# A change to a kernel

A Trainium2 kernel in raw Bass. Each change is traced through the code before it is run; then its result is given, and at the end why.

## The inputs

From the reference program:

~~~python
kernel_name = 'mk_dlrm_tower_d1_rec_r8_9a555a'
~~~

The reference program's inputs, by name, type and shape:

~~~text
r_dense_x: float32 [512, 128]
ids: int32 [512, 26]
tbl_0: float32 [125000, 128]
tbl_1: float32 [1000, 128]
tbl_2: float32 [12500, 128]
tbl_3: float32 [12500, 128]
tbl_4: float32 [1250, 128]
tbl_5: float32 [1000, 128]
tbl_6: float32 [1250, 128]
tbl_7: float32 [12500, 128]
tbl_8: float32 [1000, 128]
tbl_9: float32 [1000, 128]
tbl_10: float32 [1000, 128]
tbl_11: float32 [1250, 128]
tbl_12: float32 [1000, 128]
tbl_13: float32 [1000, 128]
tbl_14: float32 [1000, 128]
tbl_15: float32 [12500, 128]
tbl_16: float32 [1000, 128]
tbl_17: float32 [12500, 128]
tbl_18: float32 [1250, 128]
tbl_19: float32 [1000, 128]
tbl_20: float32 [1250, 128]
tbl_21: float32 [12500, 128]
tbl_22: float32 [12500, 128]
tbl_23: float32 [1250, 128]
tbl_24: float32 [1250, 128]
tbl_25: float32 [1000, 128]
W_top1: float32 [479, 512]
b_top1: float32 [512]
W_top2: float32 [512, 256]
b_top2: float32 [256]
W_top3: float32 [256, 1]
~~~

## The kernel

This version passes the check below.

~~~python
from contextlib import ExitStack
import concourse.bass as bass
from concourse import mybir
P = 128
B = 512
D = 128
NTAB = 26
F = NTAB + 1
DENSE = NTAB
PAIRS = F * (F - 1) // 2
N1, N2 = 512, 256
TILES = B // P
S = 32
SLOTS = P // S
FJ = F - 1
GW = SLOTS * FJ
GM = (SLOTS - 1) * S + FJ
QB = 4
GB = S // QB
BANK = 512
ZC = 3
ZK = PAIRS // ZC
C1, C2 = N1 // P, N2 // P
LOOKUP = [1, 5, 8, 9, 10, 12, 13, 14]
NL = len(LOOKUP)
EARLY = 3
FULL = NL - 1
LATER_T = 2
VOC = 1000
VC = 8
VK = VOC // VC
VM = VK // 16 * 16
ACHUNKS = [2] * (FULL - 1) + [3, 2]
ABEFORE = [sum(ACHUNKS[:_k]) for _k in range(NL + 1)]
VD = 3
RAW = 3
WARM = (4, 15)
ROWB = 3
GATHER = [f for f in range(NTAB) if f not in LOOKUP[:FULL]]
NGA = len(GATHER)
GROUPS = [([DENSE] + GATHER)[_n:min(_n + 4, NGA)] for _n in range(0, NGA, 4)]
GROUPS += [GATHER[-1:]]
NG = len(GROUPS)
def group_of(t, g):
    return [f for f in GROUPS[g] if t < LATER_T or f not in LOOKUP]
def first_tile(k):
    return 0 if k < FULL else LATER_T
AFTER_TABLE = [[] if _k == 0 else [_k - 1] for _k in range(FULL)] + [[]]
BEFORE = sum(AFTER_TABLE, [])[-1] + 1
LATER = list(range(BEFORE, 2 * NG))
LATER_BANKS = [GB * (_k + 1) // (len(LATER) + 1) for _k in range(len(LATER))]
assert NG <= BEFORE
AHEAD = 2
def features_up_to(c):
    return next(n for n in range(F) if n * (2 * F - n - 1) // 2 >= (c + 1) * ZK)
APACK = features_up_to(0)
APACK_MORE = 4
PPACK = 6
DPACK = F - 1 - APACK - APACK_MORE - PPACK
def runs(group):
    out = []
    for k, f in enumerate(group):
        if out and out[-1][1] + out[-1][2] == f:
            out[-1][2] += 1
        else:
            out.append([k, f, 1])
    return out
def build(nc, dense, ids, tables, W1, b1, W2, b2, W3, y):
    fp32 = mybir.dt.float32
    fp32r = mybir.dt.float32r
    u32 = mybir.dt.uint32
    i32 = mybir.dt.int32
    ALU = mybir.AluOpType
    ACT = mybir.ActivationFunctionType
    with ExitStack() as ctx:
        def sb(name, shape, dt=fp32):
            return ctx.enter_context(nc.sbuf_tensor(name, shape, dt))
        def ps(name, shape):
            return ctx.enter_context(nc.psum_tensor(name, shape, fp32))
        def sem(name):
            return ctx.enter_context(nc.semaphore(name))
        ids_sb = sb("ids_sb", [P, TILES, NTAB], i32)
        ids_r = sb("ids_r", [P, TILES, NTAB], fp32r)
        idsT = sb("idsT", [NTAB, B], fp32r)
        rows = sb("rows", [P, ROWB, NGA, D])
        dense_sb = sb("dense_sb", [P, TILES, D])
        ident = sb("ident", [P, P])
        ident_r = sb("ident_r", [P, P], fp32r)
        vnr_i = sb("vnr_i", [P, VC], i32)
        vnr = sb("vnr", [P, VC])
        table_raw = sb("table_raw", [VK, RAW, VC, D])
        table_hi = sb("table_hi", [VK, 2, VC, D], fp32r)
        table_lo = sb("table_lo", [VK, 2, VC, D], fp32r)
        onehot = sb("onehot", [VK, 2, VC, B], fp32r)
        featT = sb("featT", [P, TILES, S, SLOTS, S])
        denseT = sb("denseT", [P, TILES, P])
        gram = sb("gram", [P, 2, FJ, S])
        gramT = sb("gramT", [P, FJ, S])
        away = sb("away", [VK, ACHUNKS[FULL - 1] + ACHUNKS[NL - 1], B])
        z = sb("z", [P, 2, PAIRS])
        zT = sb("zT", [ZK, ZC, 2, P])
        w1z = sb("w1z", [ZK, ZC, N1])
        w1d = sb("w1d", [D, N1])
        w2 = sb("w2", [P, C1, N2])
        w3 = sb("w3", [P, C2])
        b1c = sb("b1c", [P, C1])
        b2c = sb("b2c", [P, C2])
        h1T = sb("h1T", [P, 2, C1, P])
        h2T = sb("h2T", [P, 2, C2, P])
        y_row = sb("y_row", [1, P, TILES])
        ps_tp = [ps(f"ps_tp{i}", [P, 4, P]) for i in range(2)]
        ps_gram = [ps(f"ps_gram{i}", [P, BANK]) for i in range(2)]
        ps_z = ps("ps_z", [P, BANK // P, P])
        ps_h1 = [ps(f"ps_h1{i}", [P, TILES, P]) for i in range(2)]
        last_z = [ps_tp[0][0:ZK, 0, :], ps_z[0:ZK, 1, :], ps_gram[0][0:ZK, 0:P]]
        ps_h2 = [ps("ps_h2", [P, BANK // P, P])] * (TILES - 1) + [ps_tp[1]]
        table_bank = [ps_gram[k % 2] for k in range(FULL)] + [ps_h2[0][:, :, :].rearrange("d t p -> d (t p)")]
        ids_in = sem("ids_in")
        dense_in = sem("dense_in")
        w1_in = sem("w1_in")
        w2_in = sem("w2_in")
        small_in = sem("small_in")
        raw_in = [sem(f"raw_in_{i}") for i in range(RAW)]
        ident_zero = sem("ident_zero")
        ident_ready = sem("ident_ready")
        vnr_ready = sem("vnr_ready")
        rows_in = [[sem(f"rows_in_{t}_{g}") for g in range(NG)] for t in range(TILES)]
        pad_ready = sem("pad_ready")
        rim_ready = sem("rim_ready")
        consts_ready = sem("consts_ready")
        hi_done = sem("hi_done")
        lo_done = sem("lo_done")
        ids_bc = sem("ids_bc")
        idsT_done = sem("idsT_done")
        idsT_ready = sem("idsT_ready")
        onehot_dve = sem("onehot_dve")
        away_done = sem("away_done")
        warm_done = sem("warm_done")
        onehot_act = sem("onehot_act")
        table_done = sem("table_done")
        table_used = sem("table_used")
        group_done = sem("group_done")
        group_used = sem("group_used")
        gram_done = sem("gram_done")
        gram_act = sem("gram_act")
        gram_dve = sem("gram_dve")
        gramT_done = sem("gramT_done")
        z_done = sem("z_done")
        z_pool = sem("z_pool")
        z_act = sem("z_act")
        ztp_done = sem("ztp_done")
        zT_done = sem("zT_done")
        ztp_last = sem("ztp_last")
        zT_first = sem("zT_first")
        h1_done = sem("h1_done")
        h1_relu = sem("h1_relu")
        h2_done = sem("h2_done")
        h2_relu = sem("h2_relu")
        y_done = sem("y_done")
        y_copied = sem("y_copied")
        y_out = sem("y_out")
        block = ctx.enter_context(nc.Block())
        @block.sync
        def _(sp):
            def load_table(k):
                src = tables[LOOKUP[k]].rearrange("(k c) d -> k c d", c=VC)
                if k >= RAW:
                    sp.wait_ge(hi_done, k - RAW + 1)
                    sp.wait_ge(lo_done, k - RAW + 1)
                sp.dma_start(table_raw[0:VM, k % RAW], src[0:VM]).then_inc(raw_in[k % RAW], 16)
                sp.dma_start(table_raw[VM:VK, k % RAW], src[VM:VK]).then_inc(raw_in[k % RAW], 16)
            sp.dma_start(ids_sb[:, :, :], ids.rearrange("(p t) f -> p t f", t=TILES)).then_inc(ids_in, 16)
            for k in range(RAW):
                load_table(k)
            sp.dma_start(dense_sb[:, :, :], dense.rearrange("(p t) d -> p t d", t=TILES)).then_inc(dense_in, 16)
            for k in range(RAW, NL):
                load_table(k)
            sp.dma_start(w1z[:, :, :], W1[0:PAIRS, :].rearrange("(c k) n -> k c n", c=ZC)).then_inc(w1_in, 16)
            sp.dma_start(w1d[:, :], W1[PAIRS:PAIRS + D, :]).then_inc(w1_in, 16)
            sp.dma_start(w2[:, :, :], W2.rearrange("(c p) n -> p c n", p=P)).then_inc(w2_in, 16)
            with nc.allow_non_contiguous_dma(reason="three short vectors laid along the partitions"):
                sp.dma_start(b1c[:, :], b1.rearrange("(c p) -> p c", p=P)).then_inc(small_in, 16)
                sp.dma_start(b2c[:, :], b2.rearrange("(c p) -> p c", p=P)).then_inc(small_in, 16)
                sp.dma_start(w3[:, :], W3.rearrange("(c p) o -> p (c o)", p=P)).then_inc(small_in, 16)
            sp.wait_ge(y_copied, TILES)
            sp.dma_start(y.rearrange("(a b) o -> a (b o)", a=1), y_row[:, :, :].rearrange("a p t -> a (p t)")
                         ).then_inc(y_out, 16)
            sp.wait_ge(y_out, 16)
        @block.gpsimd
        def _(pool):
            nc.gpsimd.memset(ident[:, :], 0.0).then_inc(ident_zero, 1)
            nc.gpsimd.iota(vnr_i[:, :], pattern=[[1, VC]], base=0, channel_multiplier=VC).then_inc(vnr_ready, 1)
            pool.wait_ge(ident_zero, 1)
            nc.gpsimd.affine_select(out=ident[:, :], in_=ident[:, :], compare_op=ALU.not_equal, fill=1.0,
                                    base=0, pattern=[[-1, P]], channel_multiplier=1).then_inc(ident_ready, 1)
            pool.wait_ge(ident_ready, 1)
            nc.gpsimd.memset(gram[P - S:P, :, :, :], 0.0).then_inc(rim_ready, 1)
            pool.wait_ge(ids_in, 16)
            group_nr = {f: g for g, group in enumerate(GROUPS) for f in group}
            for t in range(TILES):
                if t >= ROWB:
                    pool.wait_ge(group_done, NG * (t - ROWB + 1))
                for n, f in enumerate(GATHER):
                    if f not in group_of(t, group_nr[f]):
                        continue
                    pool.indirect_dma_start(
                        out=rows[:, t % ROWB, n, :], out_offset=None, in_=tables[f],
                        in_offset=bass.IndirectOffsetOnAxis(ap=ids_sb[:, t, f:f + 1].bitcast(u32), axis=0),
                    ).then_inc(rows_in[t][group_nr[f]], 16)
            t = TILES - 1
            pool.wait_ge(gramT_done, 2 * (t + 1))
            pool.wait_ge(ztp_done, t - 1)
            for j in range(F - 1 - PPACK, F - 1):
                at = j * (2 * F - j - 1) // 2
                nc.gpsimd.tensor_copy(z[:, t % 2, at:at + F - 1 - j], gramT[:, j, j:FJ]).then_inc(z_pool, 1)
        @block.tensor
        def _(pe):
            def keep_busy(count):
                for _ in range(count):
                    nc.tensor.matmul(ps_z[:, :, :], ident_r[:, :],
                                     ident_r[:, :].rearrange("k (o p) -> k o p", o=1).broadcast_to([P, BANK // P, P]),
                                     start=True, stop=True)
            def broadcast_ids(k):
                f = LOOKUP[k]
                t = first_tile(k)
                if k < EARLY:
                    for t in range(TILES):
                        last = nc.tensor.matmul(ps_h1[k % 2][:, t, :], ids_r[:, t, f:f + 1].broadcast_to([P, P]),
                                                ident_r[:, :], start=True, stop=True)
                else:
                    pe.wait_ge(idsT_ready, 1)
                    last = nc.tensor.matmul(ps_h1[k % 2][0:VK, t:TILES, :].rearrange("k t p -> k (t p)"),
                                            ident_r[0:NTAB, f:f + 1].broadcast_to([NTAB, VK]), idsT[:, t * P:B],
                                            start=True, stop=True)
                last.then_inc(ids_bc, 1)
            def lookup(k):
                if 2 <= k < FULL:
                    pe.wait_ge(table_used, k - 1)
                at = first_tile(k) * P
                pe.wait_ge(hi_done, k + 1)
                pe.wait_ge(lo_done, k + 1)
                for c in range(VC):
                    if c in (0, VD):
                        pe.wait_ge(onehot_dve, 2 * k + c // VD + 1)
                    if c == VD and k + 2 < NL:
                        pe.wait_ge(away_done, ABEFORE[max(k, 1) + 1])
                        broadcast_ids(k + 2)
                    if c >= VC - ACHUNKS[k]:
                        pe.wait_ge(onehot_act, ABEFORE[k + 1] - VC + c + 1)
                    for part in (table_hi, table_lo):
                        last = nc.tensor.matmul(table_bank[k][:, at:B], part[:, k % 2, c, :], onehot[:, k % 2, c, at:B],
                                                start=c == 0 and part is table_hi,
                                                stop=c == VC - 1 and part is table_lo)
                last.then_inc(table_done, 1)
            def transpose_group(n):
                t, g = n // NG, n % NG
                if n >= 2:
                    pe.wait_ge(group_used, n - 1)
                pe.wait_ge(rows_in[t][g], 16 * len([f for f in group_of(t, g) if f != DENSE]))
                for k, f in enumerate(group_of(t, g)):
                    if f == DENSE and t == 0:
                        pe.wait_ge(dense_in, 16)
                    src = dense_sb[:, t, :] if f == DENSE else rows[:, t % ROWB, GATHER.index(f), :]
                    last = nc.tensor.transpose(ps_tp[n % 2][:, k, :], src, ident[:, :])
                last.then_inc(group_done, 1)
            def gram_banks(t, banks):
                if banks[0] == 0:
                    pe.wait_ge(group_used, NG * (t + 1))
                    pe.wait_ge(table_used, FULL if t < LATER_T else NL)
                    if t == 0:
                        pe.wait_ge(pad_ready, 2)
                for g in banks:
                    n = t * GB + g
                    if n >= 2:
                        pe.wait_ge(gram_act, n - 1)
                        pe.wait_ge(gram_dve, n - 1)
                    for k in range(QB):
                        q = g * QB + k
                        last = nc.tensor.matmul(ps_gram[n % 2][0:GM, k * GW:(k + 1) * GW],
                                                featT[:, t, q, :, :].rearrange("d s f -> d (s f)")[:, 1:1 + GM],
                                                featT[:, t, q, :, 0:FJ], start=True, stop=True)
                    last.then_inc(gram_done, 1)
            def transpose_z(t):
                pe.wait_ge(z_done, (F - 1) * (t + 1))
                if t >= 1:
                    pe.wait_ge(zT_done, t)
                for c in range(ZC):
                    last = nc.tensor.transpose(ps_z[0:ZK, c, :], z[:, t % 2, c * ZK:(c + 1) * ZK], ident[:, :])
                last.then_inc(ztp_done, 1)
            def transpose_last_z(c):
                t = TILES - 1
                pe.wait_ge(z_act, APACK if c == 0 else APACK + APACK_MORE)
                if c >= 1:
                    packed = features_up_to(c) - APACK - APACK_MORE
                    pe.wait_ge(z_done, (F - 1) * t + min(packed, DPACK))
                    pe.wait_ge(zT_done, t)
                if c == ZC - 1:
                    pe.wait_ge(z_pool, PPACK)
                nc.tensor.transpose(last_z[c], z[:, t % 2, c * ZK:(c + 1) * ZK], ident[:, :]).then_inc(ztp_last, 1)
            def layer1_last_pairs(c):
                t = TILES - 1
                if c == 0:
                    pe.wait_ge(zT_first, 1)
                else:
                    pe.wait_ge(zT_done, t + c)
                for half in range(2):
                    for n in range(C1 // 2):
                        m = slice((half * C1 // 2 + n) * P, (half * C1 // 2 + n + 1) * P)
                        last = nc.tensor.matmul(ps_h1[half][:, n, :], w1z[:, c, m], zT[:, c, t % 2, :],
                                                start=False, stop=n == C1 // 2 - 1 and c == ZC - 1)
                    if c == ZC - 1:
                        last.then_inc(h1_done, 1)
            def layer1_dense(t, half):
                if t == 0:
                    pe.wait_ge(w1_in, 32)
                else:
                    pe.wait_ge(h1_relu, C1 * (t - 1) + C1 // 2 * (half + 1))
                for n in range(C1 // 2):
                    m = slice((half * C1 // 2 + n) * P, (half * C1 // 2 + n + 1) * P)
                    nc.tensor.matmul(ps_h1[half][:, n, :], w1d[:, m], denseT[:, t, :], start=n == 0, stop=False)
            def layer1(t, half):
                layer1_dense(t, half)
                pe.wait_ge(zT_done, t + 1)
                for n in range(C1 // 2):
                    m = slice((half * C1 // 2 + n) * P, (half * C1 // 2 + n + 1) * P)
                    for c in range(ZC):
                        last = nc.tensor.matmul(ps_h1[half][:, n, :], w1z[:, c, m], zT[:, c, t % 2, :],
                                                start=False, stop=n == C1 // 2 - 1 and c == ZC - 1)
                last.then_inc(h1_done, 1)
            def layer2(t, chunks=range(C1)):
                if t == 0:
                    pe.wait_ge(w2_in, 16)
                elif t < TILES - 1 and chunks[0] == 0:
                    pe.wait_ge(y_copied, t)
                for c in chunks:
                    pe.wait_ge(h1_relu, C1 * t + c + 1)
                    for n in range(C2):
                        last = nc.tensor.matmul(ps_h2[t][:, n, :], w2[:, c, n * P:(n + 1) * P], h1T[:, t % 2, c, :],
                                                start=c == 0 and n == 0, stop=c == C1 - 1 and n == C2 - 1)
                if chunks[-1] == C1 - 1:
                    last.then_inc(h2_done, 1)
            def layer3(t):
                pe.wait_ge(h2_relu, C2 * (t + 1))
                if t == 0:
                    pe.wait_ge(small_in, 48)
                for c in range(C2):
                    last = nc.tensor.matmul(ps_h2[t][0:1, C2, :], w3[:, c:c + 1], h2T[:, t % 2, c, :],
                                            start=c == 0, stop=c == C2 - 1)
                last.then_inc(y_done, 1)
            pe.wait_ge(consts_ready, 2)
            keep_busy(WARM[0])
            pe.wait_ge(consts_ready, 3)
            broadcast_ids(0)
            broadcast_ids(1)
            for t in range(TILES):
                last = nc.tensor.matmul(ps_h2[0][0:NTAB, t, :], ids_r[:, t, :], ident_r[:, :], start=True, stop=True)
            last.then_inc(idsT_done, 1)
            keep_busy(WARM[1])
            pe.wait_ge(ident_ready, 1)
            for k in range(NL):
                lookup(k)
                for n in AFTER_TABLE[k]:
                    transpose_group(n)
            at = 0
            for bank, n in zip(LATER_BANKS, LATER):
                gram_banks(0, range(at, bank))
                transpose_group(n)
                at = bank
            gram_banks(0, range(at, GB))
            gram_banks(1, range(0, 4))
            transpose_group(2 * NG)
            gram_banks(1, range(4, GB))
            transpose_z(0)
            transpose_group(2 * NG + 1)
            for t in range(2, TILES):
                for half in range(2):
                    layer1(t - 2, half)
                transpose_group(NG * t + AHEAD)
                transpose_z(t - 1)
                if t < TILES - 1:
                    transpose_group(NG * t + AHEAD + 1)
                    transpose_group(NG * t + AHEAD + 2)
                    layer2(t - 2, range(0, 2))
                    transpose_group(NG * t + NG - 1)
                    layer2(t - 2, range(2, C1))
                else:
                    layer2(t - 2)
                    layer1(t - 1, 0)
                    transpose_group(NG * t + AHEAD + 1)
                    layer3(t - 2)
                    layer1(t - 1, 1)
                    transpose_group(NG * t + AHEAD + 2)
                    transpose_group(NG * t + NG - 1)
                    layer2(t - 1, range(0, 2))
                gram_banks(t, range(0, 4))
                if t < TILES - 1:
                    layer3(t - 2)
                    transpose_group(NG * (t + 1))
                gram_banks(t, range(4, GB))
                if t < TILES - 1:
                    transpose_group(NG * (t + 1) + 1)
            t = TILES - 1
            for half in range(2):
                layer1_dense(t, half)
            layer2(t - 1, range(2, C1))
            transpose_last_z(0)
            transpose_last_z(1)
            layer1_last_pairs(0)
            transpose_last_z(2)
            layer1_last_pairs(1)
            layer1_last_pairs(2)
            layer2(t)
            layer3(t - 1)
            layer3(t)
        @block.scalar
        def _(act):
            def split_hi(k):
                act.wait_ge(raw_in[k % RAW], 32 * (k // RAW + 1))
                if k >= 2:
                    act.wait_ge(table_done, k - 1)
                nc.scalar.copy(table_hi[:, k % 2], table_raw[:, k % RAW]).then_inc(hi_done, 1)
            def away_at(k):
                return 0 if k % 2 == (FULL - 1) % 2 else ACHUNKS[FULL - 1]
            def write_away(k):
                act.wait_ge(ids_bc, k + 1)
                if k == 0:
                    act.wait_ge(onehot_dve, 2)
                if k >= 2:
                    act.wait_ge(onehot_act, ABEFORE[k - 1])
                t = first_tile(k)
                for a in range(ACHUNKS[k]):
                    c = VC - ACHUNKS[k] + a
                    nc.scalar.activation(away[:, away_at(k) + a, t * P:B],
                                         ps_h1[k % 2][0:VK, t:TILES, :].rearrange("k t p -> k (t p)"),
                                         ACT.Abs, scale=-1.0, bias=vnr[0:VK, c:c + 1]
                                         ).then_inc(away_done, 1)
            def write_onehot(k):
                if k >= 2:
                    act.wait_ge(table_done, k - 1)
                for a in range(ACHUNKS[k]):
                    act.wait_ge(away_done, ABEFORE[2] if k == 0 else ABEFORE[k] + a + 1)
                    at = first_tile(k) * P
                    nc.scalar.activation(onehot[:, k % 2, VC - ACHUNKS[k] + a, at:B], away[:, away_at(k) + a, at:B], ACT.Relu,
                                         scale=-1.0, bias=1.0).then_inc(onehot_act, 1)
            def copy_table(k):
                f = LOOKUP[k]
                act.wait_ge(table_done, k + 1)
                t = first_tile(k)
                nc.scalar.copy(featT[:, t:TILES, :, :, f].rearrange("d t q s -> d t s q"),
                               table_bank[k][:, t * P:B].rearrange("d (t s q) -> d t s q", s=SLOTS, q=S)
                               ).then_inc(table_used, 1)
            def copy_group(n):
                t, g = n // NG, n % NG
                act.wait_ge(group_done, n + 1)
                if DENSE in GROUPS[g]:
                    nc.scalar.copy(denseT[:, t, :], ps_tp[n % 2][:, GROUPS[g].index(DENSE), :])
                for k, f, m in runs(group_of(t, g)):
                    last = nc.scalar.copy(featT[:, t, :, :, f:f + m].rearrange("d q s f -> d f s q"),
                                          ps_tp[n % 2][:, k:k + m, :].rearrange("d f (s q) -> d f s q", q=S))
                last.then_inc(group_used, 1)
            def copy_gram(t, banks):
                if t >= 2:
                    act.wait_ge(gramT_done, 2 * (t - 1))
                for g in banks:
                    n = t * GB + g
                    act.wait_ge(gram_done, n + 1)
                    for s in (0, 1):
                        src = ps_gram[n % 2][s * S:(s + 1) * S, 0:QB * GW].rearrange(
                            "i (q s j) -> i s j q", q=QB, s=SLOTS)[:, s]
                        last = nc.scalar.copy(gram[s * S:(s + 1) * S, t % 2, :, g * QB:(g + 1) * QB], src)
                    last.then_inc(gram_act, 1)
            def pack_pairs(t, features):
                act.wait_ge(gramT_done, 2 * t + (1 if features[0] == 0 else 2))
                act.wait_ge(ztp_done, t - 1)
                for j in features:
                    at = j * (2 * F - j - 1) // 2
                    nc.scalar.copy(z[:, t % 2, at:at + F - 1 - j], gramT[:, j, j:FJ]).then_inc(z_act, 1)
            def relu1(t, half):
                if t == 0:
                    act.wait_ge(small_in, 48)
                act.wait_ge(h1_done, 2 * t + half + 1)
                for n in range(half * C1 // 2, (half + 1) * C1 // 2):
                    nc.scalar.activation(h1T[:, t % 2, n, :], ps_h1[n // 2][:, n % 2, :], ACT.Relu,
                                         bias=b1c[:, n:n + 1]).then_inc(h1_relu, 1)
            def relu2(t):
                act.wait_ge(h2_done, t + 1)
                for n in range(C2):
                    nc.scalar.activation(h2T[:, t % 2, n, :], ps_h2[t][:, n, :], ACT.Relu,
                                         bias=b2c[:, n:n + 1]).then_inc(h2_relu, 1)
            act.wait_ge(consts_ready, 1)
            nc.scalar.activation(away[:, 0, 0:VC], vnr[0:VK, :], ACT.Abs).then_inc(warm_done, 1)
            act.wait_ge(warm_done, 1)
            act.wait_ge(pad_ready, 1)
            nc.scalar.copy(featT[:, TILES // 2:TILES, :, 0:SLOTS - 1, F:S],
                           featT[:, 0:TILES // 2, :, 0:SLOTS - 1, F:S]).then_inc(pad_ready, 1)
            act.wait_ge(consts_ready, 3)
            split_hi(0)
            write_away(1)
            split_hi(1)
            write_away(0)
            write_onehot(0)
            for k in range(1, NL):
                write_onehot(k)
                if k == 1:
                    act.wait_ge(idsT_done, 1)
                    nc.scalar.copy(idsT[:, :], ps_h2[0][0:NTAB, :, :].rearrange("f t p -> f (t p)")
                                   ).then_inc(idsT_ready, 1)
                if k + 1 < NL:
                    write_away(k + 1)
                    split_hi(k + 1)
                copy_table(k - 1)
                for n in AFTER_TABLE[k - 1]:
                    copy_group(n)
            copy_table(NL - 1)
            for n in AFTER_TABLE[NL - 1]:
                copy_group(n)
            at = 0
            for bank, n in zip(LATER_BANKS, LATER):
                copy_gram(0, range(at, bank))
                copy_group(n)
                at = bank
            copy_gram(0, range(at, GB))
            copy_gram(1, range(0, 4))
            copy_group(2 * NG)
            copy_gram(1, range(4, GB))
            copy_group(2 * NG + 1)
            for t in range(2, TILES):
                for half in range(2):
                    relu1(t - 2, half)
                copy_group(NG * t + AHEAD)
                if t == TILES - 1:
                    relu2(t - 2)
                    relu1(t - 1, 0)
                copy_group(NG * t + AHEAD + 1)
                if t == TILES - 1:
                    relu1(t - 1, 1)
                for g in range(AHEAD + 2, NG):
                    copy_group(NG * t + g)
                if t < TILES - 1:
                    relu2(t - 2)
                copy_gram(t, range(0, 4))
                if t < TILES - 1:
                    copy_group(NG * (t + 1))
                copy_gram(t, range(4, GB))
                if t < TILES - 1:
                    copy_group(NG * (t + 1) + 1)
            t = TILES - 1
            pack_pairs(t, range(APACK))
            pack_pairs(t, range(APACK, APACK + APACK_MORE))
            act.wait_ge(ztp_last, 1)
            act.wait_ge(h1_done, 2 * (t - 1))
            nc.scalar.copy(zT[:, 0, t % 2, :], last_z[0]).then_inc(zT_first, 1)
            relu2(t - 1)
            relu1(t, 0)
            relu1(t, 1)
            relu2(t)
        @block.vector
        def _(dve):
            def split_lo(k):
                dve.wait_ge(hi_done, k + 1)
                if k >= 2:
                    dve.wait_ge(table_done, k - 1)
                nc.vector.tensor_tensor(table_lo[:, k % 2], table_raw[:, k % RAW], table_hi[:, k % 2].bitcast(fp32),
                                        ALU.subtract).then_inc(lo_done, 1)
            def write_onehot(k, starts):
                if k == 0:
                    dve.wait_ge(ids_bc, 1)
                else:
                    dve.wait_ge(away_done, ABEFORE[k + 1] if k >= 2 else ACHUNKS[1])
                if k >= 2:
                    dve.wait_ge(table_done, k - 1)
                t = first_tile(k)
                for c in starts:
                    end = VD if c == 0 else VC - ACHUNKS[k]
                    part = [VK, end - c, B - t * P]
                    nc.vector.tensor_tensor(
                        onehot[:, k % 2, c:end, t * P:B],
                        ps_h1[k % 2][0:VK, t:TILES, :].rearrange("k t (o p) -> k o (t p)", o=1).broadcast_to(part),
                        vnr[0:VK, c:end].rearrange("k (c o) -> k c o", o=1).broadcast_to(part),
                        ALU.is_equal).then_inc(onehot_dve, 1)
            def copy_gram(t, banks):
                for g in banks:
                    n = t * GB + g
                    dve.wait_ge(gram_done, n + 1)
                    if g == 0 and t >= 2:
                        dve.wait_ge(gramT_done, 2 * (t - 1))
                    if n == 0:
                        dve.wait_ge(rim_ready, 1)
                    for s in (2, 3):
                        rows_of = slice(s * S, min((s + 1) * S, GM))
                        src = ps_gram[n % 2][rows_of, 0:QB * GW].rearrange(
                            "i (q s j) -> i s j q", q=QB, s=SLOTS)[:, s]
                        last = nc.vector.tensor_copy(gram[rows_of, t % 2, :, g * QB:(g + 1) * QB], src)
                    last.then_inc(gram_dve, 1)
            def transpose_gram(t, part):
                low, high = (0, APACK) if part == 0 else (APACK, FJ)
                dve.wait_ge(gram_act, (t + 1) * GB)
                dve.wait_ge(gram_dve, (t + 1) * GB)
                if t >= 1:
                    dve.wait_ge(z_done, (F - 1) * t)
                nc.vector.transpose(gramT[:, low:high, :].rearrange("b j i -> b (j i)"),
                                    gram[:, t % 2, low:high, :].rearrange("p j q -> p (j q)")).then_inc(gramT_done, 1)
            def pack_pairs(t, features):
                dve.wait_ge(gramT_done, 2 * (t + 1))
                if t >= 2:
                    dve.wait_ge(ztp_done, t - 1)
                for j in features:
                    at = j * (2 * F - j - 1) // 2
                    nc.vector.tensor_copy(z[:, t % 2, at:at + F - 1 - j], gramT[:, j, j:FJ]).then_inc(z_done, 1)
            def copy_zT(t):
                dve.wait_ge(ztp_done, t + 1)
                if t >= 2:
                    dve.wait_ge(h1_done, 2 * (t - 1))
                nc.vector.tensor_copy(zT[:, :, t % 2, :], ps_z[0:ZK, 0:ZC, :]).then_inc(zT_done, 1)
            def copy_last_zT(c):
                t = TILES - 1
                dve.wait_ge(ztp_last, c + 1)
                dve.wait_ge(h1_done, 2 * (t - 1))
                nc.vector.tensor_copy(zT[:, c, t % 2, :], last_z[c]).then_inc(zT_done, 1)
            def copy_y(t):
                dve.wait_ge(y_done, t + 1)
                nc.vector.tensor_copy(y_row[:, :, t], ps_h2[t][0:1, C2, :]).then_inc(y_copied, 1)
            dve.wait_ge(vnr_ready, 1)
            nc.vector.tensor_copy(vnr[:, :], vnr_i[:, :]).then_inc(consts_ready, 1)
            dve.wait_ge(ident_ready, 1)
            nc.vector.tensor_copy(ident_r[:, :], ident[:, :]).then_inc(consts_ready, 1)
            nc.vector.memset(featT[:, 0:TILES // 2, :, 0:SLOTS - 1, F:S], 0.0).then_inc(pad_ready, 1)
            dve.wait_ge(ids_in, 16)
            nc.vector.tensor_copy(ids_r[:, :, :], ids_sb[:, :, :]).then_inc(consts_ready, 1)
            dve.wait_ge(consts_ready, 3)
            write_onehot(0, [0, VD])
            split_lo(0)
            for k in range(1, NL):
                write_onehot(k, [0])
                split_lo(k)
                write_onehot(k, [VD])
            copy_gram(0, range(GB))
            transpose_gram(0, 0)
            copy_gram(1, range(0, 1))
            transpose_gram(0, 1)
            copy_gram(1, range(1, 2))
            pack_pairs(0, range(0, 8))
            copy_gram(1, range(2, 3))
            pack_pairs(0, range(8, 17))
            copy_gram(1, range(3, 4))
            pack_pairs(0, range(17, F - 1))
            copy_gram(1, range(4, GB))
            copy_zT(0)
            for part in range(2):
                transpose_gram(1, part)
            pack_pairs(1, range(F - 1))
            for t in range(2, TILES):
                copy_zT(t - 1)
                if t == TILES - 1:
                    copy_y(t - 2)
                copy_gram(t, range(0, 5))
                if t < TILES - 1:
                    copy_y(t - 2)
                copy_gram(t, range(5, GB))
                for part in range(2):
                    transpose_gram(t, part)
                pack_pairs(t, range(F - 1) if t < TILES - 1 else range(APACK + APACK_MORE, F - 1 - PPACK))
            copy_last_zT(1)
            copy_last_zT(2)
            copy_y(TILES - 2)
            copy_y(TILES - 1)
_INS = ["r_dense_x", "ids"] + [f"tbl_{i}" for i in range(NTAB)] + ["W_top1", "b_top1", "W_top2", "b_top2", "W_top3"]
def kernel(**inputs):
    import numpy as _np
    import concourse.bacc as _bacc
    from concourse import mybir as _mybir
    from concourse.bass_utils import run_bass_kernel_spmd as _run
    nc = _bacc.Bacc("TRN2", target_bir_lowering=False, num_devices=1)
    arrays, aps = {}, []
    for name in _INS:
        a = _np.ascontiguousarray(inputs[name])
        arrays[f"in_{name}"] = a
        aps.append(nc.dram_tensor(f"in_{name}", a.shape, _mybir.dt.from_np(a.dtype), kind="ExternalInput").ap())
    y = nc.dram_tensor("out_y", (B, 1), _mybir.dt.float32, kind="ExternalOutput").ap()
    dense, ids = aps[0:2]
    W1, b1, W2, b2, W3 = aps[2 + NTAB:]
    build(nc, dense, ids, aps[2:2 + NTAB], W1, b1, W2, b2, W3, y)
    r = _run(nc, [arrays], core_ids=[0])
    return r.results[0]["out_y"]
~~~

## The check

Each version is built for the chip and then run in the instruction-level simulator with its race detector on. The run must end, and the outputs must be finite and agree with the reference within bounds. A version can fail by a data race, a semaphore race, a deadlock, NaN or inf, wrong values, a read of memory that it has not written, or a refusal by the build. The simulator fills memory that was never written with NaN and refuses most reads of bytes that still belong to an earlier tile. The race detector takes semaphore waits and drains, with what follows from them, as order. Queue order serves between TensorE's matmuls and transposes, except in the row-tile case below; on another engine it does not order a compute instruction's write after an earlier compute instruction's read, whatever the distance. It also counts as data races, when nothing orders them, two engines on one PSUM bank and 32-partition quadrant, reads included; two matmuls from different row tiles of one tiling mode into one bank and quadrant; and two Pool instructions in which different Q7 cores both read or both write the same 16 partitions, the cores being counted from each operand's start partition. A wait on an engine's compute instruction covers its earlier compute instructions. Most reads of SBUF or PSUM bytes last written under another tensor's name are refused, padding included.

## Change 1, to the kernel above

~~~diff
--- before.py
+++ after.py
@@ -54,9 +54,9 @@
 def features_up_to(c):
     return next(n for n in range(F) if n * (2 * F - n - 1) // 2 >= (c + 1) * ZK)
 APACK = features_up_to(0)
-APACK_MORE = 4
-PPACK = 6
-DPACK = F - 1 - APACK - APACK_MORE - PPACK
+PACK_ACT = [range(0, 3), range(APACK, APACK + 4)]
+PACK_POOL = [range(3, APACK), range(F - 7, F - 1)]
+PACK_DVE = range(APACK + 4, F - 7)
 def runs(group):
     out = []
     for k, f in enumerate(group):
@@ -113,6 +113,7 @@
         ps_z = ps("ps_z", [P, BANK // P, P])
         ps_h1 = [ps(f"ps_h1{i}", [P, TILES, P]) for i in range(2)]
         last_z = [ps_tp[0][0:ZK, 0, :], ps_z[0:ZK, 1, :], ps_gram[0][0:ZK, 0:P]]
+        last_h2 = [ps_tp[1][:, 0, :], ps_gram[1][:, 0:P]]
         ps_h2 = [ps("ps_h2", [P, BANK // P, P])] * (TILES - 1) + [ps_tp[1]]
         table_bank = [ps_gram[k % 2] for k in range(FULL)] + [ps_h2[0][:, :, :].rearrange("d t p -> d (t p)")]
         ids_in = sem("ids_in")
@@ -208,11 +209,12 @@
                         in_offset=bass.IndirectOffsetOnAxis(ap=ids_sb[:, t, f:f + 1].bitcast(u32), axis=0),
                     ).then_inc(rows_in[t][group_nr[f]], 16)
             t = TILES - 1
-            pool.wait_ge(gramT_done, 2 * (t + 1))
             pool.wait_ge(ztp_done, t - 1)
-            for j in range(F - 1 - PPACK, F - 1):
-                at = j * (2 * F - j - 1) // 2
-                nc.gpsimd.tensor_copy(z[:, t % 2, at:at + F - 1 - j], gramT[:, j, j:FJ]).then_inc(z_pool, 1)
+            for part in range(2):
+                pool.wait_ge(gramT_done, 2 * t + part + 1)
+                for j in PACK_POOL[part]:
+                    at = j * (2 * F - j - 1) // 2
+                    nc.gpsimd.tensor_copy(z[:, t % 2, at:at + F - 1 - j], gramT[:, j, j:FJ]).then_inc(z_pool, 1)
         @block.tensor
         def _(pe):
             def keep_busy(count):
@@ -289,13 +291,11 @@
                 last.then_inc(ztp_done, 1)
             def transpose_last_z(c):
                 t = TILES - 1
-                pe.wait_ge(z_act, APACK if c == 0 else APACK + APACK_MORE)
+                pe.wait_ge(z_act, sum(len(js) for js in PACK_ACT[0:min(c, 1) + 1]))
+                pe.wait_ge(z_pool, sum(len(js) for js in PACK_POOL[0:c // 2 + 1]))
                 if c >= 1:
-                    packed = features_up_to(c) - APACK - APACK_MORE
-                    pe.wait_ge(z_done, (F - 1) * t + min(packed, DPACK))
+                    pe.wait_ge(z_done, (F - 1) * t + min(features_up_to(c) - PACK_DVE[0], len(PACK_DVE)))
                     pe.wait_ge(zT_done, t)
-                if c == ZC - 1:
-                    pe.wait_ge(z_pool, PPACK)
                 nc.tensor.transpose(last_z[c], z[:, t % 2, c * ZK:(c + 1) * ZK], ident[:, :]).then_inc(ztp_last, 1)
             def layer1_last_pairs(c):
                 t = TILES - 1
@@ -330,7 +330,7 @@
             def layer2(t, chunks=range(C1)):
                 if t == 0:
                     pe.wait_ge(w2_in, 16)
-                elif t < TILES - 1 and chunks[0] == 0:
+                elif chunks[0] == 0:
                     pe.wait_ge(y_copied, t)
                 for c in chunks:
                     pe.wait_ge(h1_relu, C1 * t + c + 1)
@@ -339,11 +339,22 @@
                                                 start=c == 0 and n == 0, stop=c == C1 - 1 and n == C2 - 1)
                 if chunks[-1] == C1 - 1:
                     last.then_inc(h2_done, 1)
+            def layer2_last():
+                t = TILES - 1
+                for n in range(C2):
+                    for c in range(C1):
+                        pe.wait_ge(h1_relu, C1 * t + c + 1)
+                        last = nc.tensor.matmul(last_h2[n], w2[:, c, n * P:(n + 1) * P], h1T[:, t % 2, c, :],
+                                                start=c == 0, stop=c == C1 - 1)
+                    last.then_inc(h2_done, 1)
             def layer3(t):
-                pe.wait_ge(h2_relu, C2 * (t + 1))
                 if t == 0:
                     pe.wait_ge(small_in, 48)
+                if t < TILES - 1:
+                    pe.wait_ge(h2_relu, C2 * (t + 1))
                 for c in range(C2):
+                    if t == TILES - 1:
+                        pe.wait_ge(h2_relu, C2 * t + c + 1)
                     last = nc.tensor.matmul(ps_h2[t][0:1, C2, :], w3[:, c:c + 1], h2T[:, t % 2, c, :],
                                             start=c == 0, stop=c == C2 - 1)
                 last.then_inc(y_done, 1)
@@ -404,12 +415,12 @@
                 layer1_dense(t, half)
             layer2(t - 1, range(2, C1))
             transpose_last_z(0)
+            layer1_last_pairs(0)
             transpose_last_z(1)
-            layer1_last_pairs(0)
             transpose_last_z(2)
             layer1_last_pairs(1)
             layer1_last_pairs(2)
-            layer2(t)
+            layer2_last()
             layer3(t - 1)
             layer3(t)
         @block.scalar
@@ -469,10 +480,10 @@
                             "i (q s j) -> i s j q", q=QB, s=SLOTS)[:, s]
                         last = nc.scalar.copy(gram[s * S:(s + 1) * S, t % 2, :, g * QB:(g + 1) * QB], src)
                     last.then_inc(gram_act, 1)
-            def pack_pairs(t, features):
-                act.wait_ge(gramT_done, 2 * t + (1 if features[0] == 0 else 2))
+            def pack_pairs(t, part):
+                act.wait_ge(gramT_done, 2 * t + part + 1)
                 act.wait_ge(ztp_done, t - 1)
-                for j in features:
+                for j in PACK_ACT[part]:
                     at = j * (2 * F - j - 1) // 2
                     nc.scalar.copy(z[:, t % 2, at:at + F - 1 - j], gramT[:, j, j:FJ]).then_inc(z_act, 1)
             def relu1(t, half):
@@ -483,10 +494,11 @@
                     nc.scalar.activation(h1T[:, t % 2, n, :], ps_h1[n // 2][:, n % 2, :], ACT.Relu,
                                          bias=b1c[:, n:n + 1]).then_inc(h1_relu, 1)
             def relu2(t):
-                act.wait_ge(h2_done, t + 1)
                 for n in range(C2):
-                    nc.scalar.activation(h2T[:, t % 2, n, :], ps_h2[t][:, n, :], ACT.Relu,
-                                         bias=b2c[:, n:n + 1]).then_inc(h2_relu, 1)
+                    act.wait_ge(h2_done, t + 1 + (n if t == TILES - 1 else 0))
+                    src = last_h2[n] if t == TILES - 1 else ps_h2[t][:, n, :]
+                    nc.scalar.activation(h2T[:, t % 2, n, :], src, ACT.Relu, bias=b2c[:, n:n + 1]
+                                         ).then_inc(h2_relu, 1)
             act.wait_ge(consts_ready, 1)
             nc.scalar.activation(away[:, 0, 0:VC], vnr[0:VK, :], ACT.Abs).then_inc(warm_done, 1)
             act.wait_ge(warm_done, 1)
@@ -545,11 +557,11 @@
                 if t < TILES - 1:
                     copy_group(NG * (t + 1) + 1)
             t = TILES - 1
-            pack_pairs(t, range(APACK))
-            pack_pairs(t, range(APACK, APACK + APACK_MORE))
+            pack_pairs(t, 0)
             act.wait_ge(ztp_last, 1)
             act.wait_ge(h1_done, 2 * (t - 1))
             nc.scalar.copy(zT[:, 0, t % 2, :], last_z[0]).then_inc(zT_first, 1)
+            pack_pairs(t, 1)
             relu2(t - 1)
             relu1(t, 0)
             relu1(t, 1)
@@ -659,7 +671,7 @@
                 copy_gram(t, range(5, GB))
                 for part in range(2):
                     transpose_gram(t, part)
-                pack_pairs(t, range(F - 1) if t < TILES - 1 else range(APACK + APACK_MORE, F - 1 - PPACK))
+                pack_pairs(t, range(F - 1) if t < TILES - 1 else PACK_DVE)
             copy_last_zT(1)
             copy_last_zT(2)
             copy_y(TILES - 2)
~~~

### Trace

1. The hunks in the diff's order:
- Constants: `PACK_ACT`, `PACK_POOL`, `PACK_DVE` replace `APACK_MORE`, `PPACK`, `DPACK`.
- `last_h2`: views of banks `ps_tp[1]` and `ps_gram[1]`.
- Pool tail: two parts, with `gramT_done`, `z_pool`, `z`.
- `transpose_last_z`: waits on `z_act`, `z_pool`, `z_done`.
- `layer2`: condition of the `y_copied` wait.
- `layer2_last`: new, two groups and two `h2_done` increments; `layer3` waits per chunk on `h2_relu`.
- TensorE tail: `layer1_last_pairs(0)` before `transpose_last_z(1)`; `layer2_last()` replaces `layer2(t)`.
- ScalarE `pack_pairs(t, part)`, `relu2` and the tail order.
- VectorE: last tile packs `PACK_DVE`.

2. Constants. ZK = 351/3 = 117. n(53-n)/2 gives 98 at n=4 and 120 at n=5, so APACK = 5. It gives 231 at 11 and 246 at 12, so `features_up_to(1)` = 12; `features_up_to(2)` = 26. ScalarE therefore packs 0..2 and 5..8, Pool 3..4 and 20..25, and VectorE 9..19 (11 features). The union is 0..25, each once. No printed line still uses a removed name; `transpose_gram` uses only APACK.

3. Does each transpose wait for every column it reads?
- c=0 reads columns 0..116, features 0..4 (feature 4 is at 98..119). It waits for z_act >= 3 and z_pool >= 2, which cover 0..2 and 3..4.
- c=1 reads 117..233, features 4..11. It waits for z_act >= 7, z_pool >= 2 (`PACK_POOL[0:1]`) and z_done >= 78 + min(12-9, 11) = 81. VectorE's first three are 9, 10, 11. Covered.
- c=2 reads 234..350, features 11..25: z_act 7, z_pool 8, z_done 78+11 = 89. Covered.

4. Pool's early part. `pool.wait_ge(gramT_done, 2 * t + part + 1)` is 7, then 8. `transpose_gram(3, 0)` writes gramT features 0..4 and makes the count 7, so features 3 and 4 are ready. VectorE may be writing features 5..25 at the time; those bytes are disjoint. The old contents of `z[:, 1]` belong to tile 1; `ztp_done >= 2` comes from `transpose_z(1)`, which itself waited for z_done 52, so both the earlier reads and writes are behind. gramT is not rewritten after tile 3. Operands are SBUF fp32 starting at partition 0 on both sides, so each Q7 core keeps its own partitions, and Pool touches no PSUM.

5. ScalarE's split pack. Part 0 waits for gramT_done 7, part 1 for 8, matching the two transpose ranges. Part 1 now follows the zT copy, so it may run after or during the PE work on chunk 0. Feature 5 starts at column 5*48/2 = 120, beyond column 116 read by `transpose_last_z(0)`. No overlap.

6. Can the new order deadlock? Follow PE: `transpose_last_z(0)` needs ScalarE part 0 and Pool part 0, both dependent on gramT_done 7. That depends on gram_act 32, gram_dve 32 and z_done 78, all produced earlier. Then `layer1_last_pairs(0)` needs zT_first, and ScalarE gives it after ztp_last 1 and h1_done 4 (`layer1(1, 1)`). ScalarE next runs part 1 with no PE dependency except ztp_done 2. PE's `transpose_last_z(1)` then finds z_act 7. VectorE finishes 9..19, then `copy_last_zT(1)` takes ztp_last 2, and `copy_last_zT(2)` takes 3. PE waits for zT_done 4 and 5. Then h1_done 7 and 8. No cycle.

7. Destination banks of the transposes. `last_z[0]` is in `ps_tp[0]`, whose last reader is ScalarE `copy_group(22)`, queued before the z_act increments; the check counts a wait on an engine's compute instruction as covering its earlier compute instructions. `last_z[1]` is in `ps_z`; zT_done >= 3 covers `copy_zT(2)`. `last_z[2]` is in `ps_gram[0]`, read last for n=30; ScalarE's and VectorE's copies precede their awaited packs. While VectorE reads ps_z for chunk 1, PE writes `ps_gram[0]`: another bank. ScalarE reading `ps_tp[0]` overlaps no PE write there.

8. ps_h1 accumulation across the reorder. `layer1_dense` starts each bank with `start=n == 0`, after h1_relu 10 and 12. The Trainium skill's PSUM page states that a start clears bits over the written bank and quadrants only; the interleaved transposes go to other banks, so the partial sums survive, and chunks 0, 1, 2 all use `start=False`.

9. `layer2_last` bank ownership. With NG = 6 the last group is n = 23, in `ps_tp[1]`, read by ScalarE before z_act 3; PE has waited for 7. `ps_gram[1]` was last read for n = 31, ScalarE on partitions 0..63 and VectorE on 64..127 (the latter up to GM). z_act 7 and z_done 89 lie after those copies. Both reused banks are free on all quadrants.

10. Does group n=1 spoil n=0? Each group starts at c=0 and runs c = 0..3; they lie in different banks, so no bits are shared. Output is 128 fp32 columns, within one bank; K and M are 128. h1T reads wait for h1_relu 13..16, each the matching `relu1(3)` output. The repeated waits for n=1 are already met.

11. h2_done arithmetic. `layer2` for tiles 0, 1, 2 gives 3. `layer2_last` gives 4 and 5. `relu2(3)` waits for `t + 1 + n`, 4 then 5. `relu2(2)` waits for 3. During ScalarE's read of `ps_tp[1]`, PE can write `ps_gram[1]` for n=1 and then `ps_h2`; both differ.

12. Does `layer3(3)` collide with ScalarE? It writes `ps_tp[1][0:1, 2, :]`. Its c=0 waits for h2_relu >= 2*3+0+1 = 7, which is the completion of the relu that read `ps_tp[1]`. The second relu reads `ps_gram[1]`, so it may still run. c=1 waits for 8, when `h2T[:, 1, 1]` exists. No other matmul enters that bank between the two, so the accumulation is whole. Its start clears bits of a finished and already consumed group.

13. `layer3(2)` waits for h2_relu 6, produced before ScalarE's `relu1(3)`. It writes the `ps_h2` bank after the reads of `relu2(2)`. VectorE reads that bank for `copy_y(2)` after y_done 3, while PE writes only `ps_tp[1]`. `copy_y(3)` reads `ps_tp[1]` after y_done 4, when h2_relu 7 had already passed. y_copied reaches 4 for the output DMA.

14. Buffer reuse in SBUF. `relu2(3)` overwrites `h2T[:, 1]`, last read by `layer3(1)`, an earlier PE instruction than the h2_done 4 one. `relu1(3)` overwrites `h1T[:, 1]`, read by `layer2(1)`, before h1_done 7. `zT[:, 0, 1]` is rewritten after h1_done 4, past `layer1(1)`.

15. The `y_copied` condition: `layer2` is called now only for tiles 0..2, so the edit leaves values 1 and 2 as before. For `layer3(0)` both waits remain, in another order.

16. Weighing. Column coverage, counts, banks and progress all close. The riskiest new access is `layer3(3)` c=0 writing `ps_tp[1]` while ScalarE still has a relu to do; it closes by `pe.wait_ge(h2_relu, C2 * t + c + 1)` together with `last_h2[1]` lying in `ps_gram[1]`. The forecast is that the version passes.

Verdict before the run: it passes the check (chance of passing: 96 in 100).

### Result

The version passed the check.

## Why change 1 passed

A near version failed with a data race:

~~~text
PsumBankConflict: PSUM bank conflict (core 0): PE WRITE(ps_h2) and the earlier Activation READ(ps_h2) both use PSUM bank 7, partitions 0-31, and nothing orders them: the earlier instruction is Activation instruction #154 and engine PE is only synchronized with Activation instructions through #153.
Prior Instruction I-1350 : ACT Activation out=[dt.float32@h2T_set+384:[[512, 128], [1, 128]]] in=[dt.float32@ps_h2_set+128:[[512, 128], [1, 128]], dt.float32@b2c_set+1:[[2, 128], [1, 1]], 1, 0] func=ActivationFunctionType.Relu  update:S[h2_relu]++1
[cut]
~~~

From that version to this one:

~~~diff
--- before.py
+++ after.py
@@ -351,6 +351,9 @@
                 if t == 0:
                     pe.wait_ge(small_in, 48)
+                if t < TILES - 1:
+                    pe.wait_ge(h2_relu, C2 * (t + 1))
                 for c in range(C2):
-                    pe.wait_ge(h2_relu, C2 * t + c + 1)
+                    if t == TILES - 1:
+                        pe.wait_ge(h2_relu, C2 * t + c + 1)
                     last = nc.tensor.matmul(ps_h2[t][0:1, C2, :], w3[:, c:c + 1], h2T[:, t % 2, c, :],
                                             start=c == 0, stop=c == C2 - 1)
@@ -492,9 +495,7 @@
                                          bias=b1c[:, n:n + 1]).then_inc(h1_relu, 1)
             def relu2(t):
-                act.wait_ge(h2_done, t + 1)
                 for n in range(C2):
+                    act.wait_ge(h2_done, t + 1 + (n if t == TILES - 1 else 0))
                     src = last_h2[n] if t == TILES - 1 else ps_h2[t][:, n, :]
-                    if t == TILES - 1:
-                        act.wait_ge(h2_done, t + n + 1)
                     nc.scalar.activation(h2T[:, t % 2, n, :], src, ACT.Relu, bias=b2c[:, n:n + 1]
                                          ).then_inc(h2_relu, 1)
~~~

The tightest place is `layer3`. For tiles 0 to 2 it writes `ps_h2[t][0:1, C2, :]` in the bank that `relu2` reads, so its first matmul must follow both relus of the tile. For tiles 0 to 2, `pe.wait_ge(h2_relu, C2 * (t + 1))` ensures this.

The near version waited for only `C2 * t + c + 1` before each chunk. The message's read goes to `h2T_set+384` = 256 + 128, so t % 2 = 1 and n = 1. It reads `ps_h2_set`, so the tile is 1, since tile 3 reads `last_h2`. The PE write is not printed; it is likely the c = 0 matmul of `layer3(1)`, released at h2_relu 3 while the second relu gives 4. That fits "#154" against "#153". Columns 256 up and 128 up differ, but the bank is one. That a bank and quadrant conflict ignores columns comes from the message and from the Trainium skill's PSUM page.

Tiles 0 and 2 had other cover: `gram_banks(2, range(0, 4))` waits on `gram_act` increments queued after `relu2(0)`, and `layer2_last` waits for h1_relu increments queued after `relu2(2)`.

Tile 3 may wait per chunk, because `last_h2` puts its second half in `ps_gram[1]`, while `layer3(3)` writes `ps_tp[1]`. The `relu2` lines differ only in form.

On a chip. No chip run of this version is shown, and a pass in the simulator leaves that open.

The trace in hindsight. The forecast was right. Steps 11 to 13 decided it: h2_done 4 and 5, h2_relu 7 and 8, and the two halves in separate banks. The recount agrees: `features_up_to` gives 5, 12 and 26; z_done 81 and 89; h1_relu 10 and 12; last group 23 and last gram bank 31. The gap is coverage. Step 13 checked the `h2_relu` wait against the bank only for `layer3(2)`, where `layer2_last` orders it anyway, and step 15 looked at `layer3(0)`. `layer3(1)`, where nothing but that wait protects the bank, was not traced. Step 16's riskiest access, `layer3(3)`, is sound. The result settles the Pool and ScalarE split packing and the reused banks as far as the simulator checks them.

To carry over. When one whole wait is split into waits per chunk, check for each tile whether the matmul writes the PSUM bank and quadrant that the remaining reads use, even in other columns. Only a tile whose remaining reads lie in another bank or quadrant can take the finer wait without other ordering.
